# A change to a kernel

A Trainium2 kernel in Tile. Each change is traced through the code before it is run; then its result is given, and at the end why.

## The inputs

From the reference program:

~~~python
kernel_name = 'mk_sandwich_d1_jaxref_r8_52352d'
_drawn_inputs = setup_inputs
def setup_inputs(seed: int=0):
    np.random.seed(seed)
    _w = jnp.asarray
    def _L0_attn_setup():
        import jax, jax.numpy as jnp
        import numpy as np
        import math
        B, T, E = (2, 256, 256)
        G, QPG, D = (4, 4, 128)
        def sinusoidal_pe(t, d, dtype):
            pos = jnp.arange(t, dtype=jnp.float32)[:, None]
            i = jnp.arange(0, d, 2, dtype=jnp.float32)
            inv_freq = jnp.exp(-(jnp.log(10000.0) * i / d))
            ang = pos * inv_freq
            pe = jnp.zeros((t, d), dtype=jnp.float32)
            pe = pe.at[:, 0::2].set(jnp.sin(ang)).at[:, 1::2].set(jnp.cos(ang))
            return pe.astype(dtype)
        key = jax.random.key(seed)
        ks = jax.random.split(key, 6)
        s = lambda fan_in: 1.0 / math.sqrt(fan_in)
        return {'x': jax.random.normal(ks[0], (B, T, E), dtype=jnp.float32), 'wq': jax.random.uniform(ks[1], (E, G * QPG * D), jnp.float32, -s(E), s(E)), 'bq': jax.random.uniform(ks[2], (G * QPG * D,), jnp.float32, -s(E), s(E)), 'wkv': jax.random.uniform(ks[3], (E, 2 * G * D), jnp.float32, -s(E), s(E)), 'bkv': jax.random.uniform(ks[4], (2 * G * D,), jnp.float32, -s(E), s(E)), 'wo': jax.random.uniform(ks[5], (G * QPG * D, E), jnp.float32, -s(G * QPG * D), s(G * QPG * D))}
    _L0_attn_in = _L0_attn_setup()
    def _L0_ffn_setup():
        import jax, jax.numpy as jnp
        import numpy as np
        H = 256
        F = 176
        E = 64
        TOP_K = 6
        CAP = 64
        SCALE = 1.0
        F_SH = 2 * F
        B, S = (1, 256)
        key = jax.random.key(seed)
        ks = jax.random.split(key, 8)
        s = 0.02
        return {'hidden_states': jax.random.normal(ks[0], (B, S, H), jnp.float32), 'gate_w': jax.random.normal(ks[1], (E, H), jnp.float32) * s, 'w_gate': jax.random.normal(ks[2], (E, H, F), jnp.float32) * s, 'w_up': jax.random.normal(ks[3], (E, H, F), jnp.float32) * s, 'w_down': jax.random.normal(ks[4], (E, F, H), jnp.float32) * s, 'sh_gate': jax.random.normal(ks[5], (F_SH, H), jnp.float32) * s, 'sh_up': jax.random.normal(ks[6], (F_SH, H), jnp.float32) * s, 'sh_down': jax.random.normal(ks[7], (H, F_SH), jnp.float32) * s}
    _L0_ffn_in = _L0_ffn_setup()
    _d = {'L0_attn_x': _L0_attn_in['x'], 'L0_attn_wq': _L0_attn_in['wq'], 'L0_attn_bq': _L0_attn_in['bq'], 'L0_attn_wkv': _L0_attn_in['wkv'], 'L0_attn_bkv': _L0_attn_in['bkv'], 'L0_attn_wo': _L0_attn_in['wo'], 'L0_ffn_gate_w': _L0_ffn_in['gate_w'], 'L0_ffn_w_gate': _L0_ffn_in['w_gate'], 'L0_ffn_w_up': _L0_ffn_in['w_up'], 'L0_ffn_w_down': _L0_ffn_in['w_down'], 'L0_ffn_sh_gate': _L0_ffn_in['sh_gate'], 'L0_ffn_sh_up': _L0_ffn_in['sh_up'], 'L0_ffn_sh_down': _L0_ffn_in['sh_down']}
    _x0 = _d['L0_attn_x']
    _d['L0_attn_x'] = jax.random.normal(jax.random.fold_in(jax.random.key(seed), 1), (8, 512, 256), dtype=_x0.dtype)
    del _x0
    return _d
def setup_inputs(seed=0):
    import zlib
    import numpy as np
    out = dict(_drawn_inputs(seed))
    spreads = {}
    factors = {'L0_attn_bq': 2.822,
     'L0_ffn_gate_w': 3.506,
     'L0_ffn_w_gate': 2.861,
     'L0_ffn_w_up': 2.748,
     'L0_ffn_w_down': 2.758}
    for name, (base, spread) in spreads.items():
        noise = np.random.default_rng([zlib.crc32(name.encode()), seed]).standard_normal(out[name].shape)
        drawn = base * np.exp(spread * noise) if base else spread * noise
        out[name] = jnp.asarray(drawn.astype(out[name].dtype))
    for name, factor in factors.items():
        out[name] = (out[name] * factor).astype(out[name].dtype)
    return out
~~~

## The kernel

This version passes the check below.

~~~python
import itertools
import math
from contextlib import ExitStack
import concourse.bass as bass
import concourse.tile as tile
from concourse import mybir
from concourse._compat import with_exitstack
from concourse.bass import ds, ts
from concourse.masks import make_identity
F32 = mybir.dt.float32
U32 = mybir.dt.uint32
I32 = mybir.dt.int32
BF16 = mybir.dt.bfloat16
AF = mybir.ActivationFunctionType
ALU = mybir.AluOpType
AX = mybir.AxisListType
P = 128
B, T, E = 8, 512, 256
NT = B * T
NI = T // P
NC = E // P
G, QPG, D = 4, 4, 128
NH = G * QPG
NX, F, TOPK, CAP = 64, 176, 6, 64
FC = F // 2
NM = NX // 2
FSH = 2 * F
SH_CHUNKS = [(0, 128), (128, 128), (256, 96)]
EPS = 1e-5
NEG = -3.0e38
BIG = 3.0e38
ROW = E + NX
EARLY = 5
PARTS = [(0, EARLY * T), (EARLY * T, (B - EARLY) * T)]
@with_exitstack
def sandwich_kernel(ctx, tc, x, wq, bq_t, wkv, bk_t, bv, wo, gate_wt, w_gate, w_up, w_down,
                    sh_gate_t, sh_up_t, sh_down_t, pe_t, out):
    nc = tc.nc
    PSUM = bass.MemoryType.PSUM
    const = ctx.enter_context(tc.tile_pool(name="const", bufs=1))
    dram = ctx.enter_context(tc.tile_pool(name="dram", bufs=1, space=bass.MemoryType.DRAM))
    small = ctx.enter_context(tc.tile_pool(name="small", bufs=4))
    ps_s = ctx.enter_context(tc.tile_pool(name="ps_s", bufs=2, space=PSUM))
    ps_t = ctx.enter_context(tc.tile_pool(name="ps_t", bufs=2, space=PSUM))
    ps_m = ctx.enter_context(tc.tile_pool(name="ps_m", bufs=2, space=PSUM))
    ps_o = ctx.enter_context(tc.tile_pool(name="ps_o", bufs=1, space=PSUM))
    x1_d = dram.tile([NT, E], F32, tag="x1_d", name="x1_d")
    xgs_d = [dram.tile([rows + 1, ROW], F32, tag=f"xg{n}_d", name=f"xg{n}_d") for n, (_, rows) in enumerate(PARTS)]
    ys_d = [dram.tile([2 * (rows + CAP), E], F32, tag=f"y{n}_d", name=f"y{n}_d")
            for n, (_, rows) in enumerate(PARTS)]
    ident = const.tile([P, P], F32, tag="ident", name="ident")
    make_identity(nc, ident)
    mhalf = const.tile([P, NI], F32, tag="mhalf", name="mhalf")
    nc.gpsimd.memset(mhalf, -0.5)
    def norm_scales(src, n, name):
        st = small.tile([P, n, 6], F32, tag="st", name=f"st_{name}")
        mv = small.tile([P, n, 2], F32, tag="mv", name=f"mv_{name}")
        for i in range(n):
            nc.vector.bn_stats(st[:, i, :], src[:, i, :])
        for i in range(n):
            nc.vector.bn_aggr(mv[:, i, :], st[:, i, :])
        ve = small.tile([P, n], F32, tag="ve", name=f"ve_{name}")
        nc.vector.tensor_scalar_add(ve, mv[:, :, 1], EPS)
        rs = small.tile([P, n], F32, tag="rs", name=f"rs_{name}")
        nc.gpsimd.tensor_tensor(rs, ve, mhalf[:, :n], ALU.pow)
        return mv, rs
    def normalize(dst, src, mv, rs, i):
        nc.vector.tensor_scalar(dst, src, mv[:, i, 0:1], rs[:, i : i + 1], ALU.subtract, ALU.mult)
    flip = [0]
    def evacuate(dst, src):
        flip[0] ^= 1
        if flip[0]:
            nc.scalar.copy(dst, src)
        else:
            nc.vector.tensor_copy(dst, src)
    def transpose_rows(dst, rows, name):
        for c in range(NC):
            pt = ps_t.tile([P, T], F32, tag="t", name=f"pt_{name}_{c}")
            for i in range(NI):
                nc.tensor.transpose(pt[:, ts(i, P)], rows[:, i, ts(c, P)], ident)
            evacuate(dst[:, c, :], pt)
    with ExitStack() as part:
        def pool(name, bufs):
            return part.enter_context(tc.tile_pool(name=name, bufs=bufs))
        wpool = pool("weights", 1)
        p1 = pool("p1", 1)
        p2 = pool("p2", 2)
        p3 = pool("p3", 2)
        order = ExitStack()
        order.enter_context(tc.manual_schedule(engines={mybir.EngineType.PE}))
        def load(ap, shape, name):
            t = wpool.tile(shape, F32, tag=name, name=name)
            nc.sync.dma_start(out=t, in_=ap)
            return t
        def load_x(b):
            t = p2.tile([P, NI, E], F32, tag="x", name=f"x_{b}")
            nc.sync.dma_start(out=t, in_=x[ts(b, T), :].rearrange("(i p) e -> p i e", p=P))
            return t
        x_first = load_x(0)
        wkv_sb = load(wkv.rearrange("(c p) (g k d) -> p c g k d", p=P, g=G, k=2), [P, NC, G, 2, D], "wkv_sb")
        bk_sb = load(bk_t, [D, G], "bk_sb")
        bq_sb = load(bq_t, [D, NH], "bq_sb")
        pe_sb = load(pe_t, [D, T], "pe_sb")
        bv_sb = load(bv.partition_broadcast(P), [P, G * D], "bv_sb")
        wq_sb = load(wq.rearrange("(c p) n -> p c n", p=P), [P, NC, NH * D], "wq_sb")
        wo_sb = load(wo.rearrange("(h d) e -> d h e", d=D), [D, NH, E], "wo_sb")
        gw_sb = load(gate_wt.rearrange("(c p) n -> p c n", p=P), [P, NC, NX], "gw_sb")
        sg_sb = load(sh_gate_t.rearrange("(c p) n -> p c n", p=P), [P, NC, FSH], "sg_sb")
        su_sb = load(sh_up_t.rearrange("(c p) n -> p c n", p=P), [P, NC, FSH], "su_sb")
        sd_sb = wpool.tile([P, len(SH_CHUNKS), E], F32, tag="sd_sb", name="sd_sb")
        for n, (f0, fw) in enumerate(SH_CHUNKS):
            nc.sync.dma_start(out=sd_sb[:fw, n, :], in_=sh_down_t[ds(f0, fw), :])
        mask = wpool.tile([P, T], F32, tag="mask", name="mask")
        nc.gpsimd.memset(mask, 0.0)
        nc.gpsimd.affine_select(out=mask, in_=mask, pattern=[[-1, T]], compare_op=ALU.is_ge,
                                fill=NEG, base=T - P, channel_multiplier=1)
        identb = wpool.tile([P, P], BF16, tag="identb", name="identb")
        nc.vector.tensor_copy(identb, ident)
        keyrow = wpool.tile([P, T // 2], F32, tag="keyrow", name="keyrow")
        for half in range(2):
            nc.gpsimd.iota(keyrow[ts(half, NX), :], pattern=[[-1, T // 2]], base=NT - half * (T // 2),
                           channel_multiplier=0, allow_small_or_imprecise_dtypes=True)
        offs = wpool.tile([P, 2], F32, tag="offs", name="offs")
        own = wpool.tile([P, 1], F32, tag="own", name="own")
        for odd in range(2):
            for late, (first, rows) in enumerate(PARTS):
                nc.gpsimd.memset(offs[ts(odd, CAP), late : late + 1], float(NT - first + odd * (rows + CAP)))
            nc.gpsimd.iota(own[ts(odd, CAP), :], pattern=[[0, 1]], base=0, channel_multiplier=1,
                           allow_small_or_imprecise_dtypes=True)
        turn = wpool.tile([1, NM], F32, tag="turn", name="turn")
        nc.gpsimd.iota(turn, pattern=[[-1, NM]], base=NM, channel_multiplier=0,
                       allow_small_or_imprecise_dtypes=True)
        zero = wpool.tile([P, ROW], F32, tag="zero", name="zero")
        nc.gpsimd.memset(zero, 0.0)
        for y_d, xg_d, (_, rows) in zip(ys_d, xgs_d, PARTS):
            nc.sync.dma_start(out=xg_d[rows : rows + 1, :], in_=zero[0:1, :])
            nc.sync.dma_start(out=y_d[rows : rows + CAP, :], in_=zero[:CAP, :E])
            for r in range(rows + CAP, 2 * (rows + CAP), P):
                n = min(P, 2 * (rows + CAP) - r)
                nc.sync.dma_start(out=y_d[r : r + n, :], in_=zero[:n, :E])
        seqs = {}
        live = {}
        po = {}
        def prepare(b):
            s = seqs[b] = {"x": x_first if b == 0 else load_x(b), "kt": []}
            def rows():
                mv, rs = norm_scales(s["x"], NI, f"a{b}")
                s["xn"] = p1.tile([P, NI, E], F32, tag="xn", name=f"xn_{b}")
                for i in range(NI):
                    normalize(s["xn"][:, i, :], s["x"][:, i, :], mv, rs, i)
            def turn():
                s["xnt"] = p2.tile([P, NC, T], F32, tag="xnt", name=f"xnt_{b}")
                transpose_rows(s["xnt"], s["xn"], f"a{b}")
            def keys(g):
                pk = ps_m.tile([P, T], F32, tag="m", name=f"pk_{b}_{g}")
                for c in range(NC):
                    nc.tensor.matmul(pk, lhsT=wkv_sb[:, c, g, 0, :], rhs=s["xnt"][:, c, :],
                                     start=c == 0, stop=c == NC - 1)
                kt = p2.tile([D, T], F32, tag="kt", name=f"kt_{b}_{g}", bufs=6)
                nc.vector.scalar_tensor_tensor(kt, pk, bk_sb[:, g : g + 1], pe_sb, ALU.add, ALU.add)
                s["kt"].append(kt)
            def values(i):
                if i == 0:
                    s["v"] = p2.tile([P, NI, G * D], F32, tag="v", name=f"v_{b}")
                pv = ps_m.tile([P, G * D], F32, tag="m", name=f"pv_{b}_{i}")
                for c in range(NC):
                    nc.tensor.matmul(pv, lhsT=s["xnt"][:, c, ts(i, P)], rhs=wkv_sb[:, c, :, 1, :],
                                     start=c == 0, stop=c == NC - 1)
                nc.vector.tensor_add(s["v"][:, i, :], pv, bv_sb)
            yield rows
            yield turn
            for g in range(G):
                yield lambda g=g: keys(g)
            for i in range(NI):
                yield lambda i=i: values(i)
        def queries(k):
            b, h = divmod(k, NH)
            pq = ps_m.tile([P, T], F32, tag="m", name=f"pq_{k}")
            for c in range(NC):
                nc.tensor.matmul(pq, lhsT=wq_sb[:, c, ts(h, D)], rhs=seqs[b]["xnt"][:, c, :],
                                 start=c == 0, stop=c == NC - 1)
            qt = p2.tile([D, T], F32, tag="qt", name=f"qt_{k}")
            nc.vector.scalar_tensor_tensor(qt, pq, bq_sb[:, h : h + 1], pe_sb, ALU.add, ALU.add)
            live[k] = {"qt": qt, "e": []}
        def scores(k, i):
            b, h = divmod(k, NH)
            w, l = (i + 1) * P, live[k]
            if i == 0:
                l["least"] = small.tile([P, NI], F32, tag="least", name=f"least_{k}")
                l["total"] = small.tile([P, NI], F32, tag="total", name=f"total_{k}")
            psc = ps_s.tile([P, T], F32, tag="s", name=f"psc_{k}_{i}")
            nc.tensor.matmul(psc[:, :w], lhsT=l["qt"][:, ts(i, P)], rhs=seqs[b]["kt"][h // QPG][:, :w],
                             start=True, stop=True)
            e = p2.tile([P, w], F32, tag=f"e{i}", name=f"e_{k}_{i}")
            nc.vector.tensor_tensor_reduce(
                out=e, in0=psc[:, :w], in1=mask[:, T - w :], scale=-1.0 / math.sqrt(D), scalar=BIG,
                op0=ALU.add, op1=ALU.min, accum_out=l["least"][:, i : i + 1])
            nc.scalar.activation(e, e, AF.Exp, bias=l["least"][:, i : i + 1], scale=-1.0,
                                 accum_out=l["total"][:, i : i + 1])
            l["e"].append(e)
            if i == NI - 1:
                recip = small.tile([P, NI], F32, tag="recip", name=f"recip_{k}")
                nc.vector.reciprocal(recip, l["total"])
                for n, e in enumerate(l["e"]):
                    nc.gpsimd.tensor_scalar(e, e, recip[:, n : n + 1], 1.0, ALU.mult, ALU.mult)
        BANKS = [[0], [1, 3], [2]]
        AT = {0: 0, 1: T, 3: T + 3 * P, 2: 2 * T}
        def turned(k, n):
            l = live[k]
            if n == 0:
                l["et"] = p2.tile([P, 10 * P], F32, tag="et", name=f"et_{k}")
            pt = ps_t.tile([P, T], F32, tag="t", name=f"pe_{k}_{n}")
            at = 0
            for j in BANKS[n]:
                for i in range(j, NI):
                    nc.tensor.transpose(pt[:, at : at + P], l["e"][i][:, ts(j, P)], ident)
                    at += P
            first = AT[BANKS[n][0]]
            evacuate(l["et"][:, first : first + at], pt[:, :at])
        def mix(k):
            b, h = divmod(k, NH)
            l, g = live[k], h // QPG
            pav = ps_m.tile([P, T], F32, tag="m", name=f"pav_{k}")
            order = [j for bank in BANKS for j in bank]
            for j in order:
                nc.tensor.matmul(pav[:, j * P :], lhsT=seqs[b]["v"][:, j, ts(g, D)],
                                 rhs=l["et"][:, AT[j] : AT[j] + T - j * P],
                                 start=j == 0, stop=j == order[-1])
            l["ao"] = p2.tile([D, T], F32, tag="ao", name=f"ao_{k}", bufs=3)
            evacuate(l["ao"], pav)
        def project(k):
            b, h = divmod(k, NH)
            if h == 0:
                po[b] = [ps_o.tile([P, 2, E], F32, tag=f"o{n}", name=f"po_{b}_{n}") for n in range(2)]
            ao = live.pop(k)["ao"]
            for i in range(NI):
                nc.tensor.matmul(po[b][i // 2][:, i % 2, :], lhsT=ao[:, ts(i, P)], rhs=wo_sb[:, h, :],
                                 start=h == 0 and i % 2 == 0, stop=h == NH - 1, skip_group_check=True)
        def attended(b):
            xt, sums = seqs[b]["x"], po.pop(b)
            o = p1.tile([P, NI, E], F32, tag="o", name=f"o_{b}")
            for n in range(2):
                nc.scalar.copy(o[:, ts(n, 2), :], sums[n])
            yield
            mv, rs = norm_scales(o, NI, f"o{b}")
            yield
            for i in range(NI):
                normalize(o[:, i, :], o[:, i, :], mv, rs, i)
            for i in range(NI):
                nc.gpsimd.tensor_add(xt[:, i, :], xt[:, i, :], o[:, i, :])
            nc.sync.dma_start(out=x1_d[ts(b, T), :].rearrange("(i p) e -> p i e", p=P), in_=xt)
            yield
        keys = [None]
        def best(dst, src):
            for r in range(0, CAP, 8):
                nc.vector.max(dst[:, r : r + 8], src)
                if r + 8 < CAP:
                    nc.vector.match_replace(out=src, in_to_replace=dst[:, r : r + 8], in_values=src,
                                            imm_value=0.0)
                if r % 16 == 8:
                    yield
        def route(b, xg, xt2):
            pg = ps_m.tile([P, NI, NX], F32, tag="m", name=f"pg_{b}")
            for i in range(NI):
                for c in range(NC):
                    nc.tensor.matmul(pg[:, i, :], lhsT=xt2[:, c, ts(i, P)], rhs=gw_sb[:, c, :],
                                     start=c == 0, stop=c == NC - 1)
            yield
            most = small.tile([P, NI], F32, tag="most", name=f"most_{b}")
            nc.vector.tensor_reduce(most, pg, AX.X, ALU.max, negate=True)
            sc = p1.tile([P, NI, NX], F32, tag="sc", name=f"sc_{b}")
            total = small.tile([P, NI], F32, tag="gtotal", name=f"gtotal_{b}")
            for i in range(NI):
                nc.scalar.activation(sc[:, i, :], pg[:, i, :], AF.Exp, bias=most[:, i : i + 1],
                                     accum_out=total[:, i : i + 1])
            recip = small.tile([P, NI], F32, tag="grecip", name=f"grecip_{b}")
            nc.vector.reciprocal(recip, total)
            top = small.tile([P, NI, 8], F32, tag="top", name=f"top_{b}")
            left = p1.tile([P, NI, NX], F32, tag="left", name=f"left_{b}")
            for i in range(NI):
                s = xg[:, i, E:]
                nc.vector.tensor_scalar_mul(s, sc[:, i, :], recip[:, i : i + 1])
                nc.vector.max(top[:, i, :], s)
            nc.vector.memset(top[:, :, TOPK:], -1.0)
            for i in range(NI):
                nc.vector.match_replace(out=left[:, i, :], in_to_replace=top[:, i, :],
                                        in_values=xg[:, i, E:], imm_value=-2.0)
            chosen = p1.tile([P, NI, NX], BF16, tag="chosen", name=f"chosen_{b}")
            nc.vector.tensor_scalar(chosen, left, 0.0, None, ALU.is_lt)
            yield
            pc = ps_m.tile([P, 2, P], F32, tag="m", name=f"pc_{b}")
            for j in range(NI):
                nc.tensor.matmul(pc[ts(j // 2, NX), j % 2, :], lhsT=chosen[:, j, :], rhs=identb,
                                 start=True, stop=True)
            if b == 0:
                keys[0] = p2.tile([P, CAP + T // 2], F32, tag="keys", name="keys_0")
                nc.gpsimd.memset(keys[0][:, :CAP], 0.0)
            now = keys[0]
            nc.vector.scalar_tensor_tensor(now[:, CAP:], keyrow, float(-b * T), pc.rearrange("p j t -> p (j t)"),
                                           ALU.add, ALU.mult)
            keys[0] = p2.tile([P, CAP + T // 2], F32, tag="keys", name=f"keys_{b + 1}")
            yield from best(keys[0][:, :CAP], now)
        def tables(late):
            name = "late" if late else "early"
            pm = ps_m.tile([NX, CAP], F32, tag="m", name=f"pm_{name}")
            nc.tensor.matmul(pm, lhsT=ident[:, NX:], rhs=keys[0][:, :CAP], start=True, stop=True)
            both = p1.tile([NX, 2 * CAP], F32, tag="both", name=f"both_{name}")
            nc.vector.tensor_copy(both[:, :CAP], keys[0][:NX, :CAP])
            nc.vector.tensor_copy(both[:, CAP:], pm)
            first = p1.tile([NX, CAP], F32, tag="first", name=f"first_{name}")
            yield from best(first, both)
            if late:
                nc.vector.scalar_tensor_tensor(first, first, float(PARTS[1][1]), first, ALU.is_le, ALU.mult)
            pk = ps_m.tile([P, NM], F32, tag="m", name=f"pslot_{name}")
            cols = ident[:NX, :NX].rearrange("p (m k) -> p k m", k=2)
            for odd in range(2):
                nc.tensor.matmul(pk[ts(odd, CAP), :], lhsT=first, rhs=cols[:, odd, :], start=True, stop=True)
            rows = PARTS[late][1]
            none = p1.tile([P, NM], F32, tag="none", name=f"none_{name}")
            nc.vector.tensor_scalar(none, pk, 0.0, own, ALU.is_equal, ALU.mult)
            row = p1.tile([P, NM], F32, tag="row", name=f"row_{name}")
            nc.vector.tensor_scalar(row, pk, 0.0, float(rows - (NT - PARTS[late][0])), ALU.is_equal, ALU.mult)
            nc.vector.tensor_sub(row, row, pk)
            idx = p1.tile([P, NM, 2], U32, tag=f"idx_{name}", name=f"idx_{name}")
            nc.vector.tensor_scalar_add(idx[:, :, 0], row, float(NT - PARTS[late][0]))
            nc.vector.scalar_tensor_tensor(idx[:, :, 1], row, offs[:, late : late + 1], none, ALU.add, ALU.add)
            table[name] = idx
            if late:
                has = p1.tile([NX, 1], F32, tag="has", name="has")
                nc.vector.tensor_reduce(has, first, AX.X, ALU.max)
                ph = ps_m.tile([1, NX], F32, tag="m", name="ph")
                nc.tensor.matmul(ph, lhsT=has, rhs=ident[:NX, :NX], start=True, stop=True)
                any_ = p1.tile([1, NM], F32, tag="any", name="any")
                nc.vector.tensor_reduce(any_, ph.rearrange("o (m k) -> o m k", k=2), AX.X, ALU.max)
                nc.vector.tensor_scalar(any_, any_, 0.0, None, ALU.is_gt)
                lst = p1.tile([1, 1 + NM], F32, tag="lst", name="lst")
                nc.vector.tensor_reduce(lst[:, 0:1], any_, AX.X, ALU.add)
                nc.vector.tensor_mul(any_, any_, turn)
                for r in range(0, NM, 8):
                    nc.vector.max(lst[:, 1 + r : 9 + r], any_)
                    if r + 8 < NM:
                        nc.vector.match_replace(out=any_, in_to_replace=lst[:, 1 + r : 9 + r], in_values=any_,
                                                imm_value=0.0)
                work = table["work"] = p1.tile([1, 1 + NM], I32, tag="work", name="work")
                nc.vector.tensor_copy(work[:, 0:1], lst[:, 0:1])
                nc.vector.tensor_scalar(work[:, 1:], lst[:, 1:], -1.0, float(NM), ALU.mult, ALU.add)
        table, pairs = {}, {}
        def start_pair(m, key, name):
            l = pairs[key] = {"m": m, "late": name == "late"}
            l["wgu"] = p3.tile([P, 2, 2, 2, F], F32, tag="wgu", name=f"wgu_{key}")
            for k, w in enumerate((w_gate, w_up)):
                nc.sync.dma_start(out=l["wgu"][:, :, k, :, :].rearrange("p e c f -> p e (c f)"),
                                  in_=w[ds(m * 2, 2)].rearrange("e (p c) f -> p e (c f)", p=P))
            l["wd"] = p3.tile([FC, 2, 2, E], F32, tag="wd", name=f"wd_{key}")
            nc.sync.dma_start(out=l["wd"].rearrange("p e c h -> p e (c h)"),
                              in_=w_down[ds(m * 2, 2)].rearrange("e (p c) h -> p e (c h)", p=FC))
            if l["late"]:
                at = p3.tile([P, 1, 2], U32, tag="at", name=f"at_{key}")
                nc.vector.tensor_copy(at, table[name][:, ds(m, 1), :])
                l["gi"], l["si"] = at[:, 0, 0:1], at[:, 0, 1:2]
            else:
                l["gi"], l["si"] = table[name][:, m, 0:1], table[name][:, m, 1:2]
            l["gx"] = p3.tile([P, ROW], F32, tag="gx", name=f"gx_{key}", bufs=4)
            nc.gpsimd.indirect_dma_start(
                out=l["gx"], out_offset=None, in_=xgs_d[l["late"]][:, :],
                in_offset=bass.IndirectOffsetOnAxis(ap=l["gi"], axis=0))
        def turn_rows(key):
            l = pairs[key]
            pt = ps_t.tile([P, 2, P], F32, tag="t", name=f"ptx_{key}")
            rows = l["gx"][:, :E].rearrange("s (p c) -> s c p", c=2)
            for c in range(2):
                nc.tensor.transpose(pt[:, c, :], rows[:, c, :], ident)
            l["gxt"] = p3.tile([P, 2, P], F32, tag="gxt", name=f"gxt_{key}")
            evacuate(l["gxt"], pt)
        def gate_up(key):
            l = pairs[key]
            pgu = ps_m.tile([P, 2, F], F32, tag="m", name=f"pgu_{key}")
            for c in range(2):
                for e in range(2):
                    nc.tensor.matmul(pgu[ts(e, CAP)], lhsT=l["gxt"][:, c, ts(e, CAP)],
                                     rhs=l["wgu"][:, e, :, c, :], start=c == 0, stop=c == 1)
            l["hid"] = p3.tile([P, F], F32, tag="xhid", name=f"hid_{key}")
            nc.scalar.activation(l["hid"], pgu[:, 0, :], AF.Tanh, scale=0.5)
            nc.vector.scalar_tensor_tensor(l["hid"], l["hid"], 1.0, pgu[:, 0, :], ALU.add, ALU.mult)
            nc.vector.tensor_mul(l["hid"], l["hid"], pgu[:, 1, :])
        def turn_hidden(key):
            l = pairs[key]
            pt = ps_t.tile([P, 2, P], F32, tag="t", name=f"pth_{key}")
            cols = l["hid"].rearrange("s (p c) -> s c p", c=2)
            for c in range(2):
                nc.tensor.transpose(pt[:FC, c, :], cols[:, c, :], ident)
            l["ht"] = p3.tile([FC, 2, P], F32, tag="ht", name=f"ht_{key}")
            evacuate(l["ht"], pt[:FC])
        def down(key):
            l = pairs.pop(key)
            pd = ps_m.tile([P, E], F32, tag="m", name=f"pd_{key}")
            for c in range(2):
                for e in range(2):
                    nc.tensor.matmul(pd[ts(e, CAP), :], lhsT=l["ht"][:, c, ts(e, CAP)],
                                     rhs=l["wd"][:, e, c, :], start=c == 0, stop=c == 1)
            dd = p3.tile([P, E], F32, tag="dd", name=f"dd_{key}")
            for e in range(2):
                rows = slice(e * CAP, (e + 1) * CAP)
                nc.vector.tensor_scalar(dd[rows, :], pd[rows, :], l["gx"][rows, ds(l["m"] * 2 + (E + e), 1)],
                                        0.5, ALU.mult, ALU.mult)
            nc.gpsimd.indirect_dma_start(
                out=ys_d[l["late"]][:, :],
                out_offset=bass.IndirectOffsetOnAxis(ap=l["si"], axis=0),
                in_=dd, in_offset=None, compute_op=ALU.add)
        def experts():
            yield from tables(False)
            yield
            for m in range(NM + 4):
                for behind_, step in ((4, down), (3, turn_hidden), (2, gate_up), (1, turn_rows)):
                    if 0 <= m - behind_ < NM:
                        step(m - behind_)
                if m < NM:
                    start_pair(m, m, "early")
                yield
        def finish(b, x1=None):
            first, rows = PARTS[b >= EARLY]
            y_d = ys_d[b >= EARLY]
            ys = p2.tile([P, 2, NI, E], F32, tag="v", name=f"ys_{b}")
            for k in range(2):
                nc.sync.dma_start(out=ys[:, k], in_=y_d[ds(k * (rows + CAP) + b * T - first, T), :]
                                  .rearrange("(i p) e -> p i e", p=P))
            if x1 is None:
                x1 = residual(b)
            yield
            y = ys[:, 0]
            for i in range(NI):
                nc.gpsimd.tensor_add(y[:, i, :], y[:, i, :], ys[:, 1, i, :])
            mv, rs = norm_scales(y, NI, f"y{b}")
            yield
            for i in range(NI):
                normalize(y[:, i, :], y[:, i, :], mv, rs, i)
            for i in range(NI):
                nc.gpsimd.tensor_add(x1[:, i, :], x1[:, i, :], y[:, i, :])
            nc.sync.dma_start(out=out[ts(b, T), :].rearrange("(i p) e -> p i e", p=P), in_=x1)
            yield
        def residual(b):
            x1 = p1.tile([P, NI, E], F32, tag="xn", name=f"x1_{b}")
            nc.sync.dma_start(out=x1, in_=x1_d[ts(b, T), :].rearrange("(i p) e -> p i e", p=P))
            return x1
        def shared(b, xt2):
            hid = p1.tile([P, len(SH_CHUNKS), T], F32, tag="hid", name=f"hid_{b}")
            for n, (f0, fw) in enumerate(SH_CHUNKS):
                pgu = []
                for w_sb, name in ((sg_sb, "psg"), (su_sb, "psu")):
                    pp = ps_m.tile([P, T], F32, tag="m", name=f"{name}_{b}_{n}")
                    for c in range(NC):
                        nc.tensor.matmul(pp[:fw, :], lhsT=w_sb[:, c, ds(f0, fw)], rhs=xt2[:, c, :],
                                         start=c == 0, stop=c == NC - 1)
                    pgu.append(pp)
                gs = p2.tile([P, T], F32, tag="gs", name=f"gs_{b}_{n}")
                nc.scalar.activation(gs[:fw, :], pgu[0][:fw, :], AF.Tanh, scale=0.5)
                nc.vector.scalar_tensor_tensor(gs[:fw, :], gs[:fw, :], 1.0, pgu[0][:fw, :], ALU.add, ALU.mult)
                nc.vector.tensor_mul(hid[:fw, n, :], pgu[1][:fw, :], gs[:fw, :])
                yield
            y = p1.tile([P, NI, E], F32, tag="y", name=f"y_{b}")
            for i in range(NI):
                py = ps_m.tile([P, E], F32, tag="m", name=f"py_{b}_{i}")
                for n, (f0, fw) in enumerate(SH_CHUNKS):
                    nc.tensor.matmul(py, lhsT=hid[:fw, n, ts(i, P)], rhs=sd_sb[:fw, n, :],
                                     start=n == 0, stop=n == len(SH_CHUNKS) - 1)
                nc.scalar.mul(y[:, i, :], py, 0.5)
            nc.sync.dma_start(out=ys_d[b >= EARLY][ds(b * T - PARTS[b >= EARLY][0], T), :].rearrange("(i p) e -> p i e", p=P), in_=y)
        def feed_forward(b, xt):
            mv, rs = norm_scales(xt, NI, f"f{b}")
            yield
            xg = p1.tile([P, NI, ROW], F32, tag="xg", name=f"xg_{b}")
            for i in range(NI):
                normalize(xg[:, i, :E], xt[:, i, :], mv, rs, i)
            yield
            xt2 = p1.tile([P, NC, T], F32, tag="xt2", name=f"xt2_{b}")
            transpose_rows(xt2, xg, f"f{b}")
            yield
            yield from route(b, xg, xt2)
            nc.sync.dma_start(out=xgs_d[b >= EARLY][ds(b * T - PARTS[b >= EARLY][0], T), :].rearrange("(i p) e -> p i e", p=P), in_=xg)
            yield from shared(b, xt2)
        def after(b):
            yield from attended(b)
            yield from feed_forward(b, seqs[b]["x"])
        def finish_early():
            for b in range(EARLY):
                yield from finish(b)
        for u in prepare(0):
            u()
        queries(0)
        behind, ahead = iter(()), iter(())
        routed = itertools.chain(experts(), finish_early())
        NK = B * NH
        for k in range(NK + 2):
            b, s = divmod(k, NH)
            if s == 3 and b + 1 < B:
                ahead = prepare(b + 1)
            if k < NK:
                scores(k, 0)
                scores(k, 1)
            if k + 1 < NK:
                queries(k + 1)
            if k < NK:
                scores(k, 2)
            if 0 <= k - 1 < NK:
                turned(k - 1, 0)
            if k < NK:
                scores(k, 3)
            if 0 <= k - 1 < NK:
                turned(k - 1, 1)
                turned(k - 1, 2)
            if s >= 2:
                next(behind, None)
                if s in (9, 10):
                    next(behind, None)
            if 0 <= k - 2 < NK:
                project(k - 2)
                if s == 1:
                    behind = after(b - 1)
                    next(behind, None)
            if 0 <= k - 1 < NK:
                mix(k - 1)
            if k >= EARLY * NH + 12:
                for _ in range(2 if s % 2 else 1):
                    next(routed, None)
            if 4 <= s:
                u = next(ahead, None)
                if u:
                    u()
        for _ in behind:
            pass
        for _ in routed:
            pass
        for _ in tables(True):
            pass
        order.close()
        first = residual(EARLY)
        work = table["work"]
        n = nc.values_load(work[0:1, 0:1], min_val=0, max_val=NM)
        with tc.For_i(0, n, 1) as i:
            m = nc.values_load(work[0:1, ds(i + 1, 1)], min_val=0, max_val=NM - 1)
            start_pair(m, "late", "late")
            turn_rows("late")
            gate_up("late")
            turn_hidden("late")
            down("late")
        rest = [finish(b, first if b == EARLY else seqs[b]["x"]) for b in range(EARLY, B)]
        for _ in range(3):
            for u in rest:
                next(u, None)
def _positions():
    import numpy as np
    f = np.float32
    inv = np.exp(-(np.log(f(10000.0)) * np.arange(0, D, 2, dtype=f) / f(D))).astype(f)
    ang = np.arange(T, dtype=f)[:, None] * inv
    pe = np.zeros((T, D), f)
    pe[:, 0::2], pe[:, 1::2] = np.sin(ang), np.cos(ang)
    return pe.T
def kernel(**inputs):
    import numpy as np
    import concourse.bacc as bacc
    from concourse.bass_utils import run_bass_kernel_spmd
    a = {k: np.asarray(v) for k, v in inputs.items()}
    bkv = a["L0_attn_bkv"].reshape(G, 2, D)
    ins = {
        "x": a["L0_attn_x"].reshape(NT, E),
        "wq": a["L0_attn_wq"],
        "bq_t": a["L0_attn_bq"].reshape(NH, D).T,
        "wkv": a["L0_attn_wkv"],
        "bk_t": bkv[:, 0].T,
        "bv": bkv[:, 1].reshape(G * D),
        "wo": a["L0_attn_wo"],
        "gate_wt": a["L0_ffn_gate_w"].T,
        "w_gate": a["L0_ffn_w_gate"],
        "w_up": a["L0_ffn_w_up"],
        "w_down": a["L0_ffn_w_down"],
        "sh_gate_t": a["L0_ffn_sh_gate"].T,
        "sh_up_t": a["L0_ffn_sh_up"].T,
        "sh_down_t": a["L0_ffn_sh_down"].T,
        "pe_t": _positions(),
    }
    nc = bacc.Bacc("TRN2", target_bir_lowering=False, num_devices=1)
    arrays, args = {}, []
    for name, v in ins.items():
        v = np.ascontiguousarray(v)
        arrays[f"in_{name}"] = v
        args.append(nc.dram_tensor(f"in_{name}", v.shape, mybir.dt.from_np(v.dtype), kind="ExternalInput").ap())
    args.append(nc.dram_tensor("out_dram", (NT, E), F32, kind="ExternalOutput").ap())
    with tile.TileContext(nc) as tc:
        sandwich_kernel(tc, *args)
    r = run_bass_kernel_spmd(nc, [arrays], core_ids=[0])
    return r.results[0]["out_dram"].reshape(B, T, E)
~~~

## The check

Each version is built for the chip and then run in the instruction-level simulator with its race detector on. The run must end, and the outputs must be finite and agree with the reference within bounds. A version can fail by a data race, a semaphore race, a deadlock, NaN or inf, wrong values, a read of memory that it has not written, or a refusal by the build. The simulator fills memory that was never written with NaN and refuses most reads of bytes that still belong to an earlier tile. Tile gives a tile its slot at its first write; tiles of one tag take their slots in the order in which the code first writes them, while other ready work may be reordered; a deadlock over slots is found when the kernel is built.

## Change 1, to the kernel above

~~~diff
--- before.py
+++ after.py
@@ -66,19 +66,16 @@
         return mv, rs
     def normalize(dst, src, mv, rs, i):
         nc.vector.tensor_scalar(dst, src, mv[:, i, 0:1], rs[:, i : i + 1], ALU.subtract, ALU.mult)
-    flip = [0]
-    def evacuate(dst, src):
-        flip[0] ^= 1
-        if flip[0]:
-            nc.scalar.copy(dst, src)
-        else:
-            nc.vector.tensor_copy(dst, src)
+    def on_act(dst, src):
+        nc.scalar.copy(dst, src)
+    def on_dve(dst, src):
+        nc.vector.tensor_copy(dst, src)
     def transpose_rows(dst, rows, name):
         for c in range(NC):
             pt = ps_t.tile([P, T], F32, tag="t", name=f"pt_{name}_{c}")
             for i in range(NI):
                 nc.tensor.transpose(pt[:, ts(i, P)], rows[:, i, ts(c, P)], ident)
-            evacuate(dst[:, c, :], pt)
+            (on_act, on_dve)[c](dst[:, c, :], pt)
     with ExitStack() as part:
         def pool(name, bufs):
             return part.enter_context(tc.tile_pool(name=name, bufs=bufs))
@@ -86,8 +83,9 @@
         p1 = pool("p1", 1)
         p2 = pool("p2", 2)
         p3 = pool("p3", 2)
+        ET = mybir.EngineType
         order = ExitStack()
-        order.enter_context(tc.manual_schedule(engines={mybir.EngineType.PE}))
+        order.enter_context(tc.manual_schedule(engines={ET.PE, ET.DVE, ET.Activation, ET.Pool}))
         def load(ap, shape, name):
             t = wpool.tile(shape, F32, tag=name, name=name)
             nc.sync.dma_start(out=t, in_=ap)
@@ -198,11 +196,12 @@
             nc.scalar.activation(e, e, AF.Exp, bias=l["least"][:, i : i + 1], scale=-1.0,
                                  accum_out=l["total"][:, i : i + 1])
             l["e"].append(e)
-            if i == NI - 1:
-                recip = small.tile([P, NI], F32, tag="recip", name=f"recip_{k}")
-                nc.vector.reciprocal(recip, l["total"])
-                for n, e in enumerate(l["e"]):
-                    nc.gpsimd.tensor_scalar(e, e, recip[:, n : n + 1], 1.0, ALU.mult, ALU.mult)
+        def weigh(k):
+            l = live[k]
+            recip = small.tile([P, NI], F32, tag="recip", name=f"recip_{k}")
+            nc.vector.reciprocal(recip, l["total"])
+            for n, e in enumerate(l["e"]):
+                nc.gpsimd.tensor_scalar(e, e, recip[:, n : n + 1], 1.0, ALU.mult, ALU.mult)
         BANKS = [[0], [1, 3], [2]]
         AT = {0: 0, 1: T, 3: T + 3 * P, 2: 2 * T}
         def turned(k, n):
@@ -216,7 +215,7 @@
                     nc.tensor.transpose(pt[:, at : at + P], l["e"][i][:, ts(j, P)], ident)
                     at += P
             first = AT[BANKS[n][0]]
-            evacuate(l["et"][:, first : first + at], pt[:, :at])
+            (on_act, on_dve, on_act)[n](l["et"][:, first : first + at], pt[:, :at])
         def mix(k):
             b, h = divmod(k, NH)
             l, g = live[k], h // QPG
@@ -227,7 +226,7 @@
                                  rhs=l["et"][:, AT[j] : AT[j] + T - j * P],
                                  start=j == 0, stop=j == order[-1])
             l["ao"] = p2.tile([D, T], F32, tag="ao", name=f"ao_{k}", bufs=3)
-            evacuate(l["ao"], pav)
+            on_dve(l["ao"], pav)
         def project(k):
             b, h = divmod(k, NH)
             if h == 0:
@@ -236,20 +235,6 @@
             for i in range(NI):
                 nc.tensor.matmul(po[b][i // 2][:, i % 2, :], lhsT=ao[:, ts(i, P)], rhs=wo_sb[:, h, :],
                                  start=h == 0 and i % 2 == 0, stop=h == NH - 1, skip_group_check=True)
-        def attended(b):
-            xt, sums = seqs[b]["x"], po.pop(b)
-            o = p1.tile([P, NI, E], F32, tag="o", name=f"o_{b}")
-            for n in range(2):
-                nc.scalar.copy(o[:, ts(n, 2), :], sums[n])
-            yield
-            mv, rs = norm_scales(o, NI, f"o{b}")
-            yield
-            for i in range(NI):
-                normalize(o[:, i, :], o[:, i, :], mv, rs, i)
-            for i in range(NI):
-                nc.gpsimd.tensor_add(xt[:, i, :], xt[:, i, :], o[:, i, :])
-            nc.sync.dma_start(out=x1_d[ts(b, T), :].rearrange("(i p) e -> p i e", p=P), in_=xt)
-            yield
         keys = [None]
         def best(dst, src):
             for r in range(0, CAP, 8):
@@ -257,15 +242,13 @@
                 if r + 8 < CAP:
                     nc.vector.match_replace(out=src, in_to_replace=dst[:, r : r + 8], in_values=src,
                                             imm_value=0.0)
-                if r % 16 == 8:
-                    yield
+                yield
         def route(b, xg, xt2):
             pg = ps_m.tile([P, NI, NX], F32, tag="m", name=f"pg_{b}")
             for i in range(NI):
                 for c in range(NC):
                     nc.tensor.matmul(pg[:, i, :], lhsT=xt2[:, c, ts(i, P)], rhs=gw_sb[:, c, :],
                                      start=c == 0, stop=c == NC - 1)
-            yield
             most = small.tile([P, NI], F32, tag="most", name=f"most_{b}")
             nc.vector.tensor_reduce(most, pg, AX.X, ALU.max, negate=True)
             sc = p1.tile([P, NI, NX], F32, tag="sc", name=f"sc_{b}")
@@ -273,6 +256,7 @@
             for i in range(NI):
                 nc.scalar.activation(sc[:, i, :], pg[:, i, :], AF.Exp, bias=most[:, i : i + 1],
                                      accum_out=total[:, i : i + 1])
+            yield
             recip = small.tile([P, NI], F32, tag="grecip", name=f"grecip_{b}")
             nc.vector.reciprocal(recip, total)
             top = small.tile([P, NI, 8], F32, tag="top", name=f"top_{b}")
@@ -281,12 +265,15 @@
                 s = xg[:, i, E:]
                 nc.vector.tensor_scalar_mul(s, sc[:, i, :], recip[:, i : i + 1])
                 nc.vector.max(top[:, i, :], s)
+            yield
             nc.vector.memset(top[:, :, TOPK:], -1.0)
             for i in range(NI):
                 nc.vector.match_replace(out=left[:, i, :], in_to_replace=top[:, i, :],
                                         in_values=xg[:, i, E:], imm_value=-2.0)
             chosen = p1.tile([P, NI, NX], BF16, tag="chosen", name=f"chosen_{b}")
             nc.vector.tensor_scalar(chosen, left, 0.0, None, ALU.is_lt)
+            nc.sync.dma_start(out=xgs_d[b >= EARLY][ds(b * T - PARTS[b >= EARLY][0], T), :]
+                              .rearrange("(i p) e -> p i e", p=P), in_=xg)
             yield
             pc = ps_m.tile([P, 2, P], F32, tag="m", name=f"pc_{b}")
             for j in range(NI):
@@ -299,6 +286,7 @@
             nc.vector.scalar_tensor_tensor(now[:, CAP:], keyrow, float(-b * T), pc.rearrange("p j t -> p (j t)"),
                                            ALU.add, ALU.mult)
             keys[0] = p2.tile([P, CAP + T // 2], F32, tag="keys", name=f"keys_{b + 1}")
+            yield
             yield from best(keys[0][:, :CAP], now)
         def tables(late):
             name = "late" if late else "early"
@@ -308,7 +296,10 @@
             nc.vector.tensor_copy(both[:, :CAP], keys[0][:NX, :CAP])
             nc.vector.tensor_copy(both[:, CAP:], pm)
             first = p1.tile([NX, CAP], F32, tag="first", name=f"first_{name}")
-            yield from best(first, both)
+            yield
+            for n, _ in enumerate(best(first, both)):
+                if n % 2:
+                    yield
             if late:
                 nc.vector.scalar_tensor_tensor(first, first, float(PARTS[1][1]), first, ALU.is_le, ALU.mult)
             pk = ps_m.tile([P, NM], F32, tag="m", name=f"pslot_{name}")
@@ -371,7 +362,7 @@
             for c in range(2):
                 nc.tensor.transpose(pt[:, c, :], rows[:, c, :], ident)
             l["gxt"] = p3.tile([P, 2, P], F32, tag="gxt", name=f"gxt_{key}")
-            evacuate(l["gxt"], pt)
+            on_dve(l["gxt"], pt)
         def gate_up(key):
             l = pairs[key]
             pgu = ps_m.tile([P, 2, F], F32, tag="m", name=f"pgu_{key}")
@@ -381,8 +372,12 @@
                                      rhs=l["wgu"][:, e, :, c, :], start=c == 0, stop=c == 1)
             l["hid"] = p3.tile([P, F], F32, tag="xhid", name=f"hid_{key}")
             nc.scalar.activation(l["hid"], pgu[:, 0, :], AF.Tanh, scale=0.5)
+            l["pgu"] = pgu
+        def gate_up_hidden(key):
+            l = pairs[key]
+            pgu = l.pop("pgu")
             nc.vector.scalar_tensor_tensor(l["hid"], l["hid"], 1.0, pgu[:, 0, :], ALU.add, ALU.mult)
-            nc.vector.tensor_mul(l["hid"], l["hid"], pgu[:, 1, :])
+            nc.vector.scalar_tensor_tensor(l["hid"], l["hid"], 0.5, pgu[:, 1, :], ALU.mult, ALU.mult)
         def turn_hidden(key):
             l = pairs[key]
             pt = ps_t.tile([P, 2, P], F32, tag="t", name=f"pth_{key}")
@@ -390,7 +385,7 @@
             for c in range(2):
                 nc.tensor.transpose(pt[:FC, c, :], cols[:, c, :], ident)
             l["ht"] = p3.tile([FC, 2, P], F32, tag="ht", name=f"ht_{key}")
-            evacuate(l["ht"], pt[:FC])
+            on_dve(l["ht"], pt[:FC])
         def down(key):
             l = pairs.pop(key)
             pd = ps_m.tile([P, E], F32, tag="m", name=f"pd_{key}")
@@ -401,8 +396,7 @@
             dd = p3.tile([P, E], F32, tag="dd", name=f"dd_{key}")
             for e in range(2):
                 rows = slice(e * CAP, (e + 1) * CAP)
-                nc.vector.tensor_scalar(dd[rows, :], pd[rows, :], l["gx"][rows, ds(l["m"] * 2 + (E + e), 1)],
-                                        0.5, ALU.mult, ALU.mult)
+                nc.scalar.mul(dd[rows, :], pd[rows, :], l["gx"][rows, ds(l["m"] * 2 + (E + e), 1)])
             nc.gpsimd.indirect_dma_start(
                 out=ys_d[l["late"]][:, :],
                 out_offset=bass.IndirectOffsetOnAxis(ap=l["si"], axis=0),
@@ -416,6 +410,9 @@
                         step(m - behind_)
                 if m < NM:
                     start_pair(m, m, "early")
+                yield
+                if 0 <= m - 2 < NM:
+                    gate_up_hidden(m - 2)
                 yield
         def finish(b, x1=None):
             first, rows = PARTS[b >= EARLY]
@@ -454,8 +451,9 @@
                     pgu.append(pp)
                 gs = p2.tile([P, T], F32, tag="gs", name=f"gs_{b}_{n}")
                 nc.scalar.activation(gs[:fw, :], pgu[0][:fw, :], AF.Tanh, scale=0.5)
+                yield
                 nc.vector.scalar_tensor_tensor(gs[:fw, :], gs[:fw, :], 1.0, pgu[0][:fw, :], ALU.add, ALU.mult)
-                nc.vector.tensor_mul(hid[:fw, n, :], pgu[1][:fw, :], gs[:fw, :])
+                nc.vector.scalar_tensor_tensor(hid[:fw, n, :], gs[:fw, :], 0.5, pgu[1][:fw, :], ALU.mult, ALU.mult)
                 yield
             y = p1.tile([P, NI, E], F32, tag="y", name=f"y_{b}")
             for i in range(NI):
@@ -463,10 +461,29 @@
                 for n, (f0, fw) in enumerate(SH_CHUNKS):
                     nc.tensor.matmul(py, lhsT=hid[:fw, n, ts(i, P)], rhs=sd_sb[:fw, n, :],
                                      start=n == 0, stop=n == len(SH_CHUNKS) - 1)
-                nc.scalar.mul(y[:, i, :], py, 0.5)
-            nc.sync.dma_start(out=ys_d[b >= EARLY][ds(b * T - PARTS[b >= EARLY][0], T), :].rearrange("(i p) e -> p i e", p=P), in_=y)
-        def feed_forward(b, xt):
+                on_act(y[:, i, :], py)
+            nc.sync.dma_start(out=ys_d[b >= EARLY][ds(b * T - PARTS[b >= EARLY][0], T), :]
+                              .rearrange("(i p) e -> p i e", p=P), in_=y)
+            yield
+        def feed_forward(b):
+            xt, sums = seqs[b]["x"], po.pop(b)
+            o = p1.tile([P, NI, E], F32, tag="o", name=f"o_{b}")
+            for n in range(2):
+                nc.scalar.copy(o[:, ts(n, 2), :], sums[n])
+            yield
+            yield
+            mv, rs = norm_scales(o, NI, f"o{b}")
+            yield
+            yield
+            for i in range(NI):
+                normalize(o[:, i, :], o[:, i, :], mv, rs, i)
+            for i in range(NI):
+                nc.gpsimd.tensor_add(xt[:, i, :], xt[:, i, :], o[:, i, :])
+            nc.sync.dma_start(out=x1_d[ts(b, T), :].rearrange("(i p) e -> p i e", p=P), in_=xt)
+            yield
+            yield
             mv, rs = norm_scales(xt, NI, f"f{b}")
+            yield
             yield
             xg = p1.tile([P, NI, ROW], F32, tag="xg", name=f"xg_{b}")
             for i in range(NI):
@@ -475,12 +492,41 @@
             xt2 = p1.tile([P, NC, T], F32, tag="xt2", name=f"xt2_{b}")
             transpose_rows(xt2, xg, f"f{b}")
             yield
-            yield from route(b, xg, xt2)
-            nc.sync.dma_start(out=xgs_d[b >= EARLY][ds(b * T - PARTS[b >= EARLY][0], T), :].rearrange("(i p) e -> p i e", p=P), in_=xg)
-            yield from shared(b, xt2)
-        def after(b):
-            yield from attended(b)
-            yield from feed_forward(b, seqs[b]["x"])
+            yield
+            r, f = route(b, xg, xt2), shared(b, xt2)
+            next(r)
+            yield
+            yield
+            next(f)
+            yield
+            next(f)
+            next(r)
+            yield
+            next(f)
+            yield
+            next(f)
+            next(r)
+            yield
+            next(r)
+            yield
+            for _ in range(2):
+                next(r)
+            yield
+            next(f)
+            yield
+            next(f)
+            for _ in range(2):
+                next(r)
+            yield
+            next(f)
+            yield
+            for _ in range(2):
+                next(r)
+            yield
+            yield
+            for _ in range(2):
+                next(r)
+            yield
         def finish_early():
             for b in range(EARLY):
                 yield from finish(b)
@@ -489,6 +535,7 @@
         queries(0)
         behind, ahead = iter(()), iter(())
         routed = itertools.chain(experts(), finish_early())
+        twice = False
         NK = B * NH
         for k in range(NK + 2):
             b, s = divmod(k, NH)
@@ -497,6 +544,8 @@
             if k < NK:
                 scores(k, 0)
                 scores(k, 1)
+            if twice:
+                next(routed, None)
             if k + 1 < NK:
                 queries(k + 1)
             if k < NK:
@@ -508,24 +557,29 @@
             if 0 <= k - 1 < NK:
                 turned(k - 1, 1)
                 turned(k - 1, 2)
-            if s >= 2:
-                next(behind, None)
-                if s in (9, 10):
-                    next(behind, None)
+            if k < NK:
+                weigh(k)
+            next(behind, None)
             if 0 <= k - 2 < NK:
                 project(k - 2)
-                if s == 1:
-                    behind = after(b - 1)
-                    next(behind, None)
+            if s == 1:
+                behind = feed_forward(b - 1) if b else iter(())
+            next(behind, None)
+            active = k >= EARLY * NH + 14
+            if active:
+                next(routed, None)
             if 0 <= k - 1 < NK:
                 mix(k - 1)
-            if k >= EARLY * NH + 12:
-                for _ in range(2 if s % 2 else 1):
-                    next(routed, None)
-            if 4 <= s:
-                u = next(ahead, None)
-                if u:
-                    u()
+            if active:
+                next(routed, None)
+            u = next(ahead, None) if 4 <= s else None
+            if u:
+                u()
+            twice = active and not u and k > EARLY * NH + NH
+            if twice:
+                next(routed, None)
+        order.close()
+        order.enter_context(tc.manual_schedule(engines={ET.PE}))
         for _ in behind:
             pass
         for _ in routed:
@@ -541,6 +595,7 @@
             start_pair(m, "late", "late")
             turn_rows("late")
             gate_up("late")
+            gate_up_hidden("late")
             turn_hidden("late")
             down("late")
         rest = [finish(b, first if b == EARLY else seqs[b]["x"]) for b in range(EARLY, B)]
~~~

### Trace

1. Hunks in order.
 - `evacuate` becomes `on_act` / `on_dve`; users are the ps_t and ps_m evacuations.
 - `manual_schedule` widens from PE to PE, DVE, Activation, Pool.
 - `weigh(k)` is split out of `scores` (tags recip, e0..e3).
 - `attended` is folded into `feed_forward` (tags o, x, xg, xt2; po banks; x1_d).
 - `best` yields every round; `route` yields move; the xg store moves ahead of the pc matmul.
 - `tables` thins its yields by two.
 - `gate_up` is split, adding `gate_up_hidden` (pgu, hid).
 - The factor 0.5 moves into the hidden multiply; `down` and `shared` lose theirs; `down` scales on ScalarE.
 - `shared` and `route` are stepped by hand with `next`.
 - The main loop advances `behind` twice per k and `routed` two to four times; `order` is closed, then reopened for PE alone; the late loop calls the new step.

2. Generator counts. Could `next(r)` or `next(f)` run off its end, which inside a generator is an error? `route` yields after the exps, the max, the xg store, the keys, then eight times in `best`: 12. The `next(r)` calls are 1+1+1+1+2+2+2+2 = 12. `shared` yields twice per chunk for three chunks plus once: 7. The `next(f)` calls number 7. The twelfth `next(r)` has already issued the max at r = 56, and the seventh `next(f)` has issued the y store. Both counts match.

3. Values. `hid` is now 0.5·(tanh+1)·g·u, and `on_act(y[:, i, :], py)` and `nc.scalar.mul(dd[rows, :], pd[rows, :], ...)` drop the 0.5. The factor appears once on each path. ScalarE takes a [P,1] scale and may read PSUM; the operands are fp32. The xg store sits after the last write of `xg[:, i, E:]`, so it stores complete rows.

4. `weigh` placement. e_k is multiplied by recip on Pool in trip k, after `scores(k, 3)` wrote `total`; `turned(k, ...)` reads it in trip k+1. `live[k]` is popped only by `project(k)` in trip k+2. e tags have 2 slots: e_k waits on e_{k-2}, last read by `turned(k-2, ...)` in trip k-1. Backward, so harmless.

5. Four engines now follow code order. On these engines a slot wait therefore has to be checked against the code order: an instruction there that needs a tile must come after the last use of the tile it replaces where that use is on the same engine, or waits for an instruction that stands, in code order, behind this one, or an in-order engine can sit behind itself. Each multi-step lifetime needs this test, starting with ps_m (2 banks). `shared` writes psg and psu in one step, and DVE reads them in the next. Does another ps_m tile come between?
 - `feed_forward(b-1)` starts at s = 1 at the second `next(behind, None)` (call it B; the first is A). Odd segments run at B, even ones at A.
 - Segments: 1 copies; 3 norm of o; 5 add and x1_d store; 7 norm of xt; 9 normalize into xg; 10 transposes; 12 `next(r)`; 14 `next(f)`; 15 `next(f)`, `next(r)`; 16 and 17 likewise; 18 pc; 20 and 21 the third chunk; 22 y.
 - psg/psu are born at A (14, 16, 20) and read at B (15, 17, 21). Only `project`, which uses ps_o, stands between A and B. No third ps_m tile is requested.

6. pgu in `experts`. Tables take six steps (one for the copies, four for `best`, one for the rest), at k = 94, 95, 96, two each. First halves are then odd steps. At k = 97: step 7 before `mix`, step 8 after it, step 9 at the trip's end because `twice` is true; at k = 98, step 10 runs before `queries`. Between 7 and 8 lies one ps_m tile, pav, which takes pd's freed bank. Between 9 and 10 lie only ps_s scores. When u exists (k = 100..109) only the pair around `mix` runs, so parity holds. No forward wait.

7. keys. `tables(False)` reads `keys[0]` at k = 94. `feed_forward(4)` starts at k = 81 and its last `best` rounds are segment 25 at k = 93; `route(5)` replaces `keys[0]` in segment 18, k = 106. The right table is read.

8. Tag x in p2, 2 slots: x_0, x_1, then x_2 in x_0's slot. When does x_0 die and x_2 get written? Trips for b = 1:
 - k = 17 B: segment 1, copies of `sums`.
 - k = 18 A empty, B: `norm_scales(o, ...)`.
 - k = 19 A empty, B: normalize o, Pool adds into xt = x_0, store to x1_d. Also s == 3 sets `ahead = prepare(2)`; nothing runs yet, as it is a generator.
 - k = 20 A empty, B: segment 7, `norm_scales(xt, NI, f"f{b}")`, reading x_0.
 - k = 20 end: `u = next(ahead, None) if 4 <= s else None`. This runs `load_x(2)`, then `u()` is `rows`: `norm_scales(s["x"], ...)` puts `bn_stats` of x_2 on DVE, followed by normalizes into xn_2.
 - k = 21 A: segment 8, empty, owing to the added `yield`. B: segment 9, `normalize(xg[:, i, :E], xt[:, i, :], mv, rs, i)` on DVE, still reading x_0.

9. Does anything let these proceed? The x_2 DMA needs a slot. x_1 holds one (its residual use comes at b = 2), and x_0 holds the other until segment 9's DVE reads. DVE is in the manual set, so `bn_stats` of x_2, issued at k = 20, stands before segment 9's `normalize`, issued at k = 21. The chain: DMA x_2 waits on release of x_0; release waits on DVE normalize of xg_0; that waits in DVE order behind `bn_stats(x_2)`; that waits on DMA x_2. A closed cycle. In the earlier version DVE was not in the manual set, so the normalize could be placed ahead.

10. Could the x tag have more room? `load_x` uses `p2.tile([P, NI, E], F32, tag="x", ...)` with no `bufs`, and `p2 = pool("p2", 2)`. x_first shares the tag. Segments 8 and 9 are separated by the two yields after `norm_scales(xt, ...)`, so normalize cannot fall at k = 20. The cycle does not depend on timing, and would recur for each later sequence.

11. Remaining places. et (2), ao (3), qt (2) and kt (6) replace tiles last read in earlier trips or steps. po banks of b = 1 are first written at k = 18, after the copies at k = 17. `ExitStack` permits reuse after `close`. `ys_0` takes v_6's slot after its last `mix` at k = 112, and later ys tiles wait on earlier finishes, backward as long as `order` is open.

12. Weighing. Arithmetic, generator counts and PSUM rotation hold. The one fault is the forward slot wait on tag x between x_2's load at k = 20 and the last read of x_0 at k = 21, made fatal by fixing DVE's order. It is certain on every schedule that respects the manual order, and a slot cycle is found at build time. The forecast is a deadlock reported by the build, before any value is computed.

Verdict before the run: it deadlocks (chance of passing: 5 in 100).

### Result

The version deadlocked.

~~~text
DeadlockException: Deadlock detected!
Tile x_2_1625 (needed by I-1626, InstDMACopy from kernel.py::95) is waiting for a slot of tag 'x' of pool 'p2' (bufs=2); all of that tag's slots are held by x_0_101, x_1_536.
Tile wgu_2_7637 (needed by I-7638, InstDMACopy from kernel.py::343) is waiting for a slot of tag 'wgu' of pool 'p3' (bufs=2); all of that tag's slots are held by wgu_0_7525, wgu_1_7546.
Tile wd_2_7640 (needed by I-7641, InstDMACopy from kernel.py::346) is waiting for a slot of tag 'wd' of pool 'p3' (bufs=2); all of that tag's slots are held by wd_0_7528, wd_1_7549.
Tile psc_21_2_1663 (needed by I-1664, InstMatmult from kernel.py::190) is waiting for a slot of tag 's' of pool 'ps_s' (bufs=2); all of that tag's slots are held by psc_21_0_1648, psc_21_1_1653.
If the tiles on a line above must be live at the same time, raise bufs= for their tag or give some of them another tag.
  line 643, in kernel: with tile.TileContext(nc) as tc:
~~~

## Trying a fix

Steps 8 and 9 found this fault: the DMA at line 95 for x_2_1625 lacks one of the tag's bufs=2, held by x_0_101 and x_1_536. The psc_21_2_1663 line fits DVE standing at `bn_stats`. A repair must start `prepare` after segment 9 in code.

~~~diff
--- before.py
+++ after.py
@@ -573,5 +573,5 @@
             if active:
                 next(routed, None)
-            u = next(ahead, None) if 4 <= s else None
+            u = next(ahead, None) if 5 <= s else None
             if u:
                 u()
~~~

The load of x_2 now comes at the end of k = 21, after segment 9's normalizes. The ten steps of `prepare` fill s = 5 to 14, before `queries` needs xnt at s = 15. Expert steps shift by one around k = 100 and 110, but first halves stay odd and their total by k = 111 remains 45. A fault hidden behind this one, such as the dynamic ScalarE scale in the late loop, is the remaining risk. Chance of passing: 83 in 100.

The patched version passed the check.

The pass confirms the cause: with x_2's load one trip later the build completes, and the patched version was not run on a chip. The patch cures the fault and gives up one trip of prefetch. "must" is too strong: `bufs=3` on tag `x` is another place to mend, untested. "shift by one around k = 100 and 110" falls short: the count leads by two from k = 101 to 109. The late loop's scale raised no failure.

## Why change 1 failed

The rule, from the text of the check and the message: a tile needs a free slot of its tag at its first write, so on an engine held to code order the last read of the old tile has to precede any instruction that needs the new one. In the first kernel only PE was fixed. DVE could take the normalize of x_0 ahead of the `bn_stats` of x_2, although the code wrote them in the other order.

On a chip. The build stops while the instructions are being ordered, so no program exists and nothing reaches a chip.

The trace in hindsight. The forecast was right. Step 9 decided it, on the trips counted in step 8. Step 6 has one false count: "When u exists (k = 100..109) only the pair around `mix` runs". At k = 100 `twice` is still true from k = 99, so `if twice` runs a step before `queries`: steps 18, 19 and 20, three in all. Parity holds all the same. The yield counts of step 2 (12 and 7) and the `keys` trips of step 7 (93, 94, 106) recount correctly. Step 10 misplaces its yields: the two after `norm_scales(xt, ...)` separate segments 7 and 9, with only one between 8 and 9. One alone would already have put the normalize at k = 21, so its conclusion stands. Its claim that the cycle recurs for later sequences was not run. The patched version passed, and no second fault showed.

To carry over. When an engine is moved into the manual schedule, check for each tag that the last read of a tile on that engine comes, in code order, before any instruction there that needs the tile taking over its slot. The same holds along a chain over several engines: a last use on another engine must not wait for an instruction that stands, in code order, behind one that needs the new tile. Count the trips of each generator that issues the two.
